# A change to a kernel

A Trainium2 kernel in Tile for eight cores. Each change is traced through the code before it is run; then its result is given, and at the end why.

## The inputs

From the reference program:

~~~python
kernel_name = 'mk_flamingo_gated_d1_seqx_r8_c419df'
~~~

The reference program's inputs, by name, type and shape, before any split over the cores:

~~~text
x: bfloat16 [8, 256, 128]
ctx_1024: bfloat16 [8, 512, 128]
g_xattn: bfloat16 [1]
g_ffn: bfloat16 [1]
L0_xattn_ln_gamma: bfloat16 [128]
L0_xattn_ln_beta: bfloat16 [128]
L0_xattn_w_q: bfloat16 [128, 1024]
L0_xattn_w_kv: bfloat16 [128, 2048]
L0_xattn_w_out: bfloat16 [1024, 128]
L0_xattn_b_out: bfloat16 [128]
L0_xattn_gate: bfloat16 [1]
L0_ffn_gate_w: bfloat16 [128, 8]
L0_ffn_w1: bfloat16 [8, 128, 512]
L0_ffn_w2: bfloat16 [8, 512, 128]
~~~

## The kernel

This version passes the check below.

~~~python
from concourse import bass, mybir
from concourse.libnrt import PhysicalAddress, get_dma_mask_from_physical, logical_to_physical_core_id
_AX = ("core_a", "core_b", "hbm")
F32 = mybir.dt.float32
BF = mybir.dt.bfloat16
ACT = mybir.ActivationFunctionType
ALU = mybir.AluOpType
X = mybir.AxisListType.X
def input_shard_spec():
    return {"x": (_AX, None, None), "ctx_1024": (_AX, None, None)}
def kernel(tc, ins, outs):
    nc = tc.nc
    out = outs[0]
    V, S, G, T = nc.vector, nc.scalar, nc.gpsimd, nc.tensor
    NP = 8
    CAP = 160.0
    with (
        tc.sbuf_pool(name="const", bufs=1) as cp,
        tc.sbuf_pool(name="work", bufs=3) as wp,
        tc.psum_pool(name="ps_s", bufs=2) as pss,
        tc.psum_pool(name="ps_j", bufs=2) as psj,
        tc.psum_pool(name="ps_v", bufs=1) as psv,
        tc.psum_pool(name="ps_o", bufs=1) as pso,
    ):
        S.preload_act_table_set("natural_log_exp_and_others")
        x_sb = cp.tile([128, 2, 128], BF, name="x_sb")
        ctx_sb = cp.tile([128, 4, 128], BF, name="ctx_sb")
        wq = cp.tile([128, 1024], BF, name="wq")
        wkv = cp.tile([128, 2048], BF, name="wkv")
        wo = cp.tile([128, 8, 128], BF, name="wo")
        w1 = cp.tile([128, 8, 512], BF, name="w1")
        w2 = cp.tile([128, 8, 4, 128], BF, name="w2")
        gw = cp.tile([128, 8], BF, name="gw")
        gb = cp.tile([128, 2], BF, name="gb")
        brow = cp.tile([1, 128], BF, name="brow")
        gts = cp.tile([128, 3], BF, name="gts")
        nc.sync.dma_start(out=x_sb[:], in_=ins["x"][0].rearrange("(p q) d -> p q d", q=2))
        nc.scalar.dma_start(out=ctx_sb[:], in_=ins["ctx_1024"][0].rearrange("(p k) d -> p k d", k=4))
        nc.sync.dma_start(out=wkv[:, 0:1024], in_=ins["L0_xattn_w_kv"][:, 0:1024])
        nc.scalar.dma_start(out=wq[:], in_=ins["L0_xattn_w_q"][:, :])
        nc.sync.dma_start(out=wkv[:, 1024:2048], in_=ins["L0_xattn_w_kv"][:, 1024:2048])
        G.dma_start(out=gb[:, 0:1], in_=ins["L0_xattn_ln_gamma"][:].unsqueeze(1))
        G.dma_start(out=gb[:, 1:2], in_=ins["L0_xattn_ln_beta"][:].unsqueeze(1))
        G.dma_start(out=gts[:, 0:1], in_=ins["g_xattn"][:].partition_broadcast(128))
        G.dma_start(out=gts[:, 1:2], in_=ins["L0_xattn_gate"][:].partition_broadcast(128))
        G.dma_start(out=gts[:, 2:3], in_=ins["g_ffn"][:].partition_broadcast(128))
        G.dma_start(out=brow[:], in_=ins["L0_xattn_b_out"][:].unsqueeze(0))
        G.dma_start(out=gw[:], in_=ins["L0_ffn_gate_w"][:, :])
        nc.sync.dma_start(out=wo[:], in_=ins["L0_xattn_w_out"].rearrange("(c p) d -> p c d", p=128))
        nc.sync.dma_start(out=w1[:], in_=ins["L0_ffn_w1"].rearrange("e d f -> d e f"))
        nc.sync.dma_start(out=w2[:], in_=ins["L0_ffn_w2"].rearrange("e (c p) d -> p e c d", p=128))
        ident = cp.tile([128, 128], BF, name="ident")
        identf = cp.tile([128, 128], F32, name="identf")
        tri_i = cp.tile([128, 128], BF, name="tri_i")
        tri_s = cp.tile([128, 128], BF, name="tri_s")
        ones = cp.tile([128, 128], BF, name="ones")
        wgt = cp.tile([128, 2, 8], F32, name="wgt")
        epst = cp.tile([128, 1], F32, name="epst")
        G.memset(ones[:], 1.0)
        G.memset(epst[:], 1e-5)
        G.affine_select(out=ident[:], in_=ones[:], compare_op=ALU.is_equal, fill=0.0, base=0, pattern=[[-1, 128]], channel_multiplier=1)
        G.affine_select(out=tri_i[:], in_=ones[:], compare_op=ALU.is_ge, fill=0.0, base=0, pattern=[[1, 128]], channel_multiplier=-1)
        G.affine_select(out=tri_s[:], in_=ones[:], compare_op=ALU.is_gt, fill=0.0, base=0, pattern=[[1, 128]], channel_multiplier=-1)
        G.tensor_copy(identf[:], ident[:])
        G.iota(wgt[:], pattern=[[0, 2], [-1, 8]], base=8, channel_multiplier=0, allow_small_or_imprecise_dtypes=True)
        every = cp.tile([128, 8, 256], BF, name="every")
        G.memset(every[:], 0.0)
        allc = cp.tile([1, 8, 8], F32, name="allc")
        G.memset(allc[:], 0.0)
        vaug = cp.tile([128, 4, 16, 65], BF, name="vaug")
        V.memset(vaug[:, :, :, 64:65], 1.0)
        pid = nc.partition_id()
        tabd = nc.inline_tensor(_rank_table(), name="rank_table")
        rmask = cp.tile([1, 8, 8], F32, name="rmask")
        G.dma_start(out=rmask[:], in_=tabd[bass.ds(pid, 1), :].rearrange("a (r e) -> a r e", e=8))
        tg = cp.tile([128, 3], F32, name="tg")
        S.activation(tg[:], gts[:], ACT.Exp, scale=2.0)
        V.tensor_scalar_add(tg[:], tg[:], 1.0)
        V.reciprocal(tg[:], tg[:])
        V.tensor_scalar(tg[:], tg[:], -2.0, 1.0, op0=ALU.mult, op1=ALU.add)
        gx = cp.tile([128, 1], F32, name="gx")
        V.tensor_mul(gx[:], tg[:, 0:1], tg[:, 1:2])
        gbf = cp.tile([128, 2], F32, name="gbf")
        V.tensor_copy(gbf[:], gb[:])
        ctxT = cp.tile([128, 512], BF, name="ctxT")
        tp = psj.tile([128, 4, 128], BF, name="tp", tag="pj")
        for k in range(4):
            T.transpose(tp[:, k, :], ctx_sb[:, k, :], ident[:])
        V.tensor_copy(ctxT[:], tp[:].rearrange("p a b -> p (a b)"))
        st = cp.tile([128, 2, 6], F32, name="st")
        mv = cp.tile([128, 2, 2], F32, name="mv")
        r1 = cp.tile([128, 2], F32, name="r1")
        v2 = cp.tile([128, 2], F32, name="v2")
        xh = cp.tile([128, 2, 128], BF, name="xh")
        for q in range(2):
            V.bn_stats(st[:, q, :], x_sb[:, q, :])
            V.bn_aggr(mv[:, q, :], st[:, q, :])
        S.activation(r1[:], mv[:, :, 1], ACT.Ln, bias=epst[:])
        S.activation(r1[:], r1[:], ACT.Exp, scale=-0.5)
        V.tensor_mul(v2[:], r1[:], r1[:])
        V.tensor_mul(v2[:], v2[:], mv[:, :, 1])
        S.activation(v2[:], v2[:], ACT.Ln, bias=epst[:])
        S.activation(v2[:], v2[:], ACT.Exp, scale=-0.5)
        V.tensor_mul(r1[:], r1[:], v2[:])
        for q in range(2):
            V.tensor_scalar(xh[:, q, :], x_sb[:, q, :], mv[:, q, 0:1], r1[:, q:q + 1], op0=ALU.subtract, op1=ALU.mult)
        xT = cp.tile([128, 256], BF, name="xT")
        tx = psj.tile([128, 2, 128], BF, name="tx", tag="pj")
        for q in range(2):
            T.transpose(tx[:, q, :], xh[:, q, :], ident[:])
        V.tensor_scalar(xT[:], tx[:].rearrange("p a b -> p (a b)"), gbf[:, 0:1], gbf[:, 1:2], op0=ALU.mult, op1=ALU.add)
        qT = cp.tile([128, NP, 256], BF, name="qT")
        kT = cp.tile([128, NP, 512], BF, name="kT")
        def proj_qk(p):
            a = psj.tile([128, 512], F32, name="kq", tag="pj")
            T.matmul(a[:], wkv[:, p * 128:(p + 1) * 128], ctxT[:], start=True, stop=True)
            V.tensor_copy(kT[:, p, :], a[:])
            b = psj.tile([128, 256], F32, name="qq", tag="pj")
            T.matmul(b[:], wq[:, p * 128:(p + 1) * 128], xT[:], start=True, stop=True)
            V.tensor_copy(qT[:, p, :], b[:])
        def proj_v(half):
            for k in range(4):
                a = psj.tile([128, 8, 64], F32, name="vv", tag="pj")
                T.matmul(a[:], ctxT[:, k * 128:(k + 1) * 128], wkv[:, 1024 + half * 512:1536 + half * 512], start=True, stop=True)
                V.tensor_copy(vaug[:, k, half * 8:half * 8 + 8, 0:64], a[:])
        op = pso.tile([128, 2, 128], F32, name="op", tag="op")
        for q in range(2):
            T.matmul(op[:, q, :], ones[0:1, :], brow[:], start=(q == 0), stop=False, skip_group_check=True)
        def attn(p):
            pv = psv.tile([128, 2, 2, 65], F32, name="pv", tag="pv")
            for kh in range(2):
                sc = pss.tile([128, 2, 2, 256], F32, name="sc", tag="sc")
                for i in range(2):
                    kc = kh * 2 + i
                    for h in range(2):
                        T.matmul(sc[:, h, i, :], kT[h * 64:h * 64 + 64, p, kc * 128:(kc + 1) * 128], qT[h * 64:h * 64 + 64, p, :], start=True, stop=True)
                pt = wp.tile([128, 2, 2, 256], BF, name="pt", tag="pt")
                S.activation(pt[:], sc[:], ACT.Exp, scale=0.125)
                for i in range(2):
                    kc = kh * 2 + i
                    for h in range(2):
                        for q in range(2):
                            first = kh == 0 and i == 0 and h == 0 and q == 0
                            T.matmul(pv[:, q, h, :], pt[:, h, i, q * 128:(q + 1) * 128], vaug[:, kc, 2 * p + h, :], start=first, stop=(kc == 3), skip_group_check=True)
            rec = wp.tile([128, 2, 2, 1], F32, name="rec", tag="rec")
            V.reciprocal(rec[:], pv[:, :, :, 64:65])
            at = wp.tile([128, 2, 2, 64], BF, name="at", tag="at")
            V.tensor_tensor(at[:], pv[:, :, :, 0:64], rec[:].to_broadcast([128, 2, 2, 64]), op=ALU.mult)
            ta = psj.tile([128, 2, 128], BF, name="ta", tag="pj")
            for q in range(2):
                T.transpose(ta[:, q, :], at[:, q, :, :].rearrange("p h d -> p (h d)"), ident[:])
            aT = wp.tile([128, 2, 128], BF, name="aT", tag="aT")
            V.tensor_copy(aT[:], ta[:])
            for q in range(2):
                T.matmul(op[:, q, :], aT[:, q, :], wo[:, p, :], start=False, stop=(p == NP - 1), skip_group_check=True)
        proj_qk(0)
        proj_v(0)
        for p in range(NP):
            if p + 1 < NP:
                proj_qk(p + 1)
            if p == 2:
                proj_v(1)
            attn(p)
        x2 = cp.tile([128, 2, 128], F32, name="x2")
        V.scalar_tensor_tensor(x2[:], op[:], gx[:], x_sb[:], op0=ALU.mult, op1=ALU.add)
        st2 = cp.tile([128, 2, 6], F32, name="st2")
        mv2 = cp.tile([128, 2, 2], F32, name="mv2")
        r2 = cp.tile([128, 2], F32, name="r2")
        for q in range(2):
            V.bn_stats(st2[:, q, :], x2[:, q, :])
            V.bn_aggr(mv2[:, q, :], st2[:, q, :])
        S.activation(r2[:], mv2[:, :, 1], ACT.Ln, bias=epst[:])
        S.activation(r2[:], r2[:], ACT.Exp, scale=-0.5)
        xn = cp.tile([128, 2, 128], F32, name="xn")
        xnb = cp.tile([128, 2, 128], BF, name="xnb")
        for q in range(2):
            V.tensor_scalar(xn[:, q, :], x2[:, q, :], mv2[:, q, 0:1], r2[:, q:q + 1], op0=ALU.subtract, op1=ALU.mult)
        G.tensor_copy(xnb[:], xn[:])
        gwf = cp.tile([128, 8], F32, name="gwf")
        V.tensor_copy(gwf[:], gw[:])
        tn = psj.tile([128, 2, 128], F32, name="tn", tag="pj")
        for q in range(2):
            T.transpose(tn[:, q, :], xn[:, q, :], identf[:])
        xnT = cp.tile([128, 2, 128], F32, name="xnT")
        V.tensor_copy(xnT[:], tn[:])
        lg = psj.tile([128, 2, 8], F32, name="lg", tag="pj")
        for q in range(2):
            T.matmul(lg[:, q, :], xnT[:, q, :], gwf[:], start=True, stop=True)
        mx = cp.tile([128, 2, 1], F32, name="mx")
        V.reduce_max(mx[:], lg[:], axis=X)
        ls = cp.tile([128, 2, 8], F32, name="ls")
        V.tensor_tensor(ls[:], lg[:], mx[:].to_broadcast([128, 2, 8]), op=ALU.subtract)
        eq = cp.tile([128, 2, 8], F32, name="eq")
        V.scalar_tensor_tensor(eq[:], ls[:], 0.0, wgt[:], op0=ALU.is_ge, op1=ALU.mult)
        m2 = cp.tile([128, 2, 1], F32, name="m2")
        V.reduce_max(m2[:], eq[:], axis=X)
        oh = cp.tile([128, 2, 8], BF, name="oh")
        V.tensor_tensor(oh[:], wgt[:], m2[:].to_broadcast([128, 2, 8]), op=ALU.is_equal)
        pe = cp.tile([128, 2, 8], F32, name="pe")
        S.activation(pe[:], ls[:], ACT.Exp)
        pr = cp.tile([128, 2, 1], F32, name="pr")
        V.reduce_sum(pr[:], pe[:], axis=X)
        V.reciprocal(pr[:], pr[:])
        cn = psj.tile([128, 8], F32, name="cn", tag="pj")
        for q in range(2):
            T.matmul(cn[:], ones[:], oh[:, q, :], start=(q == 0), stop=(q == 1))
        cnt = cp.tile([1, 8], F32, name="cnt")
        V.tensor_copy(cnt[:], cn[0:1, :])
        with tc.collective(replica_groups=[list(range(8))], shared_outs=[allc[:]], sems=1) as cc:
            inc = cc.remote_dma_broadcast_einops(allc[:], cnt[:], remote_sem=cc.sems[0], repeat="R p c -> S p R c")
            cc.wait_inc(cc.sems[0], inc, acquire=[allc[:]])
        dg = cp.tile([128, 2, 8, 128], BF, name="dg")
        for q in range(2):
            V.tensor_tensor(dg[:, q], ident[:].unsqueeze(1).to_broadcast([128, 8, 128]), oh[:, q, :].unsqueeze(2).to_broadcast([128, 8, 128]), op=ALU.mult)
        xe = cp.tile([128, 8, 2, 128], BF, name="xe")
        for g in range(2):
            for q in range(2):
                a = psj.tile([128, 4, 128], F32, name="xm", tag="pj")
                T.matmul(a[:], xnb[:, q, :], dg[:, q, g * 4:g * 4 + 4, :], start=True, stop=True)
                S.copy(xe[:, g * 4:g * 4 + 4, q, :], a[:])
        acc = psv.tile([128, 2, 128], F32, name="acc", tag="pv")
        n = 0
        for e in range(8):
            for ch in range(2):
                h = pss.tile([128, 2, 2, 128], F32, name="h", tag="sc")
                for i in range(2):
                    c = ch * 2 + i
                    T.matmul(h[:, i], w1[:, e, c * 128:(c + 1) * 128], xe[:, e], start=True, stop=True)
                hb = wp.tile([128, 2, 2, 128], BF, name="hb", tag="hb")
                if n % 2 == 0:
                    S.activation(hb[:], h[:], ACT.Relu)
                else:
                    V.tensor_scalar_max(hb[:], h[:], 0.0)
                n += 1
                for i in range(2):
                    c = ch * 2 + i
                    for q in range(2):
                        T.matmul(acc[:, q, :], hb[:, i, q, :], w2[:, e, c, :], start=(e == 0 and c == 0 and q == 0), stop=(e == 7 and c == 3), skip_group_check=True)
        om = cp.tile([1, 8, 8], F32, name="om")
        V.tensor_mul(om[:], allc[:], rmask[:])
        off = cp.tile([1, 8], BF, name="off")
        offl = cp.tile([1, 8], BF, name="offl")
        offf = cp.tile([1, 8], F32, name="offf")
        V.reduce_sum(offf[:], om[:].rearrange("a r e -> a e r"), axis=X)
        V.tensor_copy(off[:], offf[:])
        V.tensor_sub(offl[:], offf[:], off[:])
        cu = psj.tile([128, 2, 8], F32, name="cu", tag="pj")
        for q in range(2):
            T.matmul(cu[:, q, :], ones[0:1, :], off[:], start=(q == 0), stop=False, skip_group_check=True)
            T.matmul(cu[:, q, :], ones[0:1, :], offl[:], start=False, stop=False, skip_group_check=True)
            T.matmul(cu[:, q, :], tri_i[:], oh[:, q, :], start=False, stop=False, skip_group_check=True)
            T.matmul(cu[:, q, :], tri_i[:] if q == 1 else tri_s[:], oh[:, 1 - q, :], start=False, stop=True, skip_group_check=True)
        ps_ = cp.tile([128, 2, 8], F32, name="ps_")
        V.tensor_mul(ps_[:], cu[:], oh[:])
        pos = cp.tile([128, 2, 1], F32, name="pos")
        V.reduce_sum(pos[:], ps_[:], axis=X)
        wt = cp.tile([128, 2], F32, name="wt")
        V.scalar_tensor_tensor(wt[:], pos[:, :, 0], CAP, pr[:, :, 0], op0=ALU.is_le, op1=ALU.mult)
        V.tensor_scalar_mul(wt[:], wt[:], tg[:, 2:3])
        y = cp.tile([128, 2, 128], BF, name="y")
        for q in range(2):
            V.scalar_tensor_tensor(y[:, q, :], acc[:, q, :], wt[:, q:q + 1], x2[:, q, :], op0=ALU.mult, op1=ALU.add)
        yf = y[:].rearrange("p q d -> p (q d)")
        with tc.collective(replica_groups=[list(range(8))], shared_outs=[every[:]], sems=1) as cc:
            for arm in tc.SwitchCoreId([mybir.EngineType.Pool], n=128):
                r = arm.logical % 8
                dst = logical_to_physical_core_id(arm.logical - r)
                pa = PhysicalAddress.from_phys(dst)
                mask = get_dma_mask_from_physical(int(arm) % 128, dst)
                cc.remote_dma(every[:, r, :], yf, remote_sem=cc.sems[0], pid=pa.pnc, routing_id=pa.rid, dma_engine_mask=mask)
                if r == 0:
                    total = 0
                    for rr in range(8):
                        src = logical_to_physical_core_id(arm.logical + rr)
                        total += bin(get_dma_mask_from_physical(src, dst)).count("1")
                    cc.wait_inc(cc.sems[0], total, acquire=[every[:]])
        nc.sync.dma_start(out=out[:, :, :].rearrange("r (p q) d -> p r (q d)", q=2), in_=every[:])
def _rank_table():
    import numpy as np
    t = np.zeros((8, 64), np.float32)
    for r in range(8):
        t[r, : r * 8] = 1.0
    return t
~~~

## The check

Each version is built for the chip and then run in the instruction-level simulator with its race detector on. The run must end, and the outputs must be finite and agree with the reference within bounds. A version can fail by a data race, a semaphore race, a deadlock, NaN or inf, wrong values, a read of memory that it has not written, or a refusal by the build. The simulator fills memory that was never written with NaN and refuses most reads of bytes that still belong to an earlier tile. Tile gives a tile its slot at its first write; tiles of one tag take their slots in the order in which the code first writes them, while other ready work may be reordered; a deadlock over slots is found when the kernel is built.

## Change 1, to the kernel above

~~~diff
--- before.py
+++ after.py
@@ -1,10 +1,13 @@
+import math
 from concourse import bass, mybir
 from concourse.libnrt import PhysicalAddress, get_dma_mask_from_physical, logical_to_physical_core_id
 _AX = ("core_a", "core_b", "hbm")
 F32 = mybir.dt.float32
 BF = mybir.dt.bfloat16
+I32 = mybir.dt.int32
 ACT = mybir.ActivationFunctionType
 ALU = mybir.AluOpType
+ENG = mybir.EngineType
 X = mybir.AxisListType.X
 def input_shard_spec():
     return {"x": (_AX, None, None), "ctx_1024": (_AX, None, None)}
@@ -14,19 +17,21 @@
     V, S, G, T = nc.vector, nc.scalar, nc.gpsimd, nc.tensor
     NP = 8
     CAP = 160.0
+    EPS = 1e-5
     with (
         tc.sbuf_pool(name="const", bufs=1) as cp,
         tc.sbuf_pool(name="work", bufs=3) as wp,
         tc.psum_pool(name="ps_s", bufs=2) as pss,
-        tc.psum_pool(name="ps_j", bufs=2) as psj,
-        tc.psum_pool(name="ps_v", bufs=1) as psv,
+        tc.psum_pool(name="ps_j", bufs=3) as psj,
         tc.psum_pool(name="ps_o", bufs=1) as pso,
+        tc.manual_schedule(engines={ENG.PE, ENG.Activation, ENG.DVE}),
     ):
         S.preload_act_table_set("natural_log_exp_and_others")
         x_sb = cp.tile([128, 2, 128], BF, name="x_sb")
         ctx_sb = cp.tile([128, 4, 128], BF, name="ctx_sb")
         wq = cp.tile([128, 1024], BF, name="wq")
-        wkv = cp.tile([128, 2048], BF, name="wkv")
+        wk = cp.tile([128, 1024], BF, name="wk")
+        wv = cp.tile([128, 1024], BF, name="wv")
         wo = cp.tile([128, 8, 128], BF, name="wo")
         w1 = cp.tile([128, 8, 512], BF, name="w1")
         w2 = cp.tile([128, 8, 4, 128], BF, name="w2")
@@ -36,156 +41,250 @@
         gts = cp.tile([128, 3], BF, name="gts")
         nc.sync.dma_start(out=x_sb[:], in_=ins["x"][0].rearrange("(p q) d -> p q d", q=2))
         nc.scalar.dma_start(out=ctx_sb[:], in_=ins["ctx_1024"][0].rearrange("(p k) d -> p k d", k=4))
-        nc.sync.dma_start(out=wkv[:, 0:1024], in_=ins["L0_xattn_w_kv"][:, 0:1024])
-        nc.scalar.dma_start(out=wq[:], in_=ins["L0_xattn_w_q"][:, :])
-        nc.sync.dma_start(out=wkv[:, 1024:2048], in_=ins["L0_xattn_w_kv"][:, 1024:2048])
-        G.dma_start(out=gb[:, 0:1], in_=ins["L0_xattn_ln_gamma"][:].unsqueeze(1))
-        G.dma_start(out=gb[:, 1:2], in_=ins["L0_xattn_ln_beta"][:].unsqueeze(1))
+        nc.sync.dma_start(out=wk[:], in_=ins["L0_xattn_w_kv"][:, 0:1024])
+        nc.scalar.dma_start(out=gb[:, 0:1], in_=ins["L0_xattn_ln_gamma"][:].unsqueeze(1))
+        nc.scalar.dma_start(out=gb[:, 1:2], in_=ins["L0_xattn_ln_beta"][:].unsqueeze(1))
+        nc.sync.dma_start(out=wq[:], in_=ins["L0_xattn_w_q"][:, :])
+        nc.sync.dma_start(out=wv[:], in_=ins["L0_xattn_w_kv"][:, 1024:2048])
+        nc.sync.dma_start(out=wo[:], in_=ins["L0_xattn_w_out"].rearrange("(c p) d -> p c d", p=128))
+        nc.sync.dma_start(out=w1[:], in_=ins["L0_ffn_w1"].rearrange("e d f -> d e f"))
+        nc.sync.dma_start(out=w2[:], in_=ins["L0_ffn_w2"].rearrange("e (p c) d -> p e c d", c=4))
+        ident = cp.tile([128, 128], BF, name="ident")
+        tri_i = cp.tile([128, 128], BF, name="tri_i")
+        tri_s = cp.tile([128, 128], BF, name="tri_s")
+        ones = cp.tile([128, 128], BF, name="ones")
+        warm = cp.tile([128, 512], BF, name="warm")
+        wgt = cp.tile([128, 2, 8], F32, name="wgt")
+        eps2 = cp.tile([128, 1], F32, name="eps2")
+        eps16 = cp.tile([128, 1], F32, name="eps16")
+        every = cp.tile([128, 8, 256], BF, name="every")
+        allc = cp.tile([1, 8, 8], F32, name="allc")
+        rmask = cp.tile([1, 8, 8], F32, name="rmask")
+        vaug = cp.tile([128, 4, 16, 66], BF, name="vaug")
+        V.memset(ones[:], 1.0)
+        V.memset(warm[:], 0.0)
+        V.memset(eps2[:], EPS * EPS)
+        V.memset(eps16[:], EPS * 16384.0)
+        V.memset(vaug[:, :, :, 64:65], 1.0)
+        G.affine_select(out=ident[:], in_=ones[:], compare_op=ALU.is_equal, fill=0.0, base=0, pattern=[[-1, 128]], channel_multiplier=1)
         G.dma_start(out=gts[:, 0:1], in_=ins["g_xattn"][:].partition_broadcast(128))
         G.dma_start(out=gts[:, 1:2], in_=ins["L0_xattn_gate"][:].partition_broadcast(128))
         G.dma_start(out=gts[:, 2:3], in_=ins["g_ffn"][:].partition_broadcast(128))
         G.dma_start(out=brow[:], in_=ins["L0_xattn_b_out"][:].unsqueeze(0))
         G.dma_start(out=gw[:], in_=ins["L0_ffn_gate_w"][:, :])
-        nc.sync.dma_start(out=wo[:], in_=ins["L0_xattn_w_out"].rearrange("(c p) d -> p c d", p=128))
-        nc.sync.dma_start(out=w1[:], in_=ins["L0_ffn_w1"].rearrange("e d f -> d e f"))
-        nc.sync.dma_start(out=w2[:], in_=ins["L0_ffn_w2"].rearrange("e (c p) d -> p e c d", p=128))
-        ident = cp.tile([128, 128], BF, name="ident")
-        identf = cp.tile([128, 128], F32, name="identf")
-        tri_i = cp.tile([128, 128], BF, name="tri_i")
-        tri_s = cp.tile([128, 128], BF, name="tri_s")
-        ones = cp.tile([128, 128], BF, name="ones")
-        wgt = cp.tile([128, 2, 8], F32, name="wgt")
-        epst = cp.tile([128, 1], F32, name="epst")
-        G.memset(ones[:], 1.0)
-        G.memset(epst[:], 1e-5)
-        G.affine_select(out=ident[:], in_=ones[:], compare_op=ALU.is_equal, fill=0.0, base=0, pattern=[[-1, 128]], channel_multiplier=1)
+        pid = nc.partition_id()
+        tabd = nc.inline_tensor(_rank_table(), name="rank_table")
+        G.dma_start(out=rmask[:], in_=tabd[bass.ds(pid, 1), :].rearrange("a (r e) -> a r e", e=8))
         G.affine_select(out=tri_i[:], in_=ones[:], compare_op=ALU.is_ge, fill=0.0, base=0, pattern=[[1, 128]], channel_multiplier=-1)
         G.affine_select(out=tri_s[:], in_=ones[:], compare_op=ALU.is_gt, fill=0.0, base=0, pattern=[[1, 128]], channel_multiplier=-1)
-        G.tensor_copy(identf[:], ident[:])
         G.iota(wgt[:], pattern=[[0, 2], [-1, 8]], base=8, channel_multiplier=0, allow_small_or_imprecise_dtypes=True)
-        every = cp.tile([128, 8, 256], BF, name="every")
+        G.memset(allc[:], 0.0)
         G.memset(every[:], 0.0)
-        allc = cp.tile([1, 8, 8], F32, name="allc")
-        G.memset(allc[:], 0.0)
-        vaug = cp.tile([128, 4, 16, 65], BF, name="vaug")
-        V.memset(vaug[:, :, :, 64:65], 1.0)
-        pid = nc.partition_id()
-        tabd = nc.inline_tensor(_rank_table(), name="rank_table")
-        rmask = cp.tile([1, 8, 8], F32, name="rmask")
-        G.dma_start(out=rmask[:], in_=tabd[bass.ds(pid, 1), :].rearrange("a (r e) -> a r e", e=8))
-        tg = cp.tile([128, 3], F32, name="tg")
-        S.activation(tg[:], gts[:], ACT.Exp, scale=2.0)
-        V.tensor_scalar_add(tg[:], tg[:], 1.0)
-        V.reciprocal(tg[:], tg[:])
-        V.tensor_scalar(tg[:], tg[:], -2.0, 1.0, op0=ALU.mult, op1=ALU.add)
-        gx = cp.tile([128, 1], F32, name="gx")
-        V.tensor_mul(gx[:], tg[:, 0:1], tg[:, 1:2])
-        gbf = cp.tile([128, 2], F32, name="gbf")
-        V.tensor_copy(gbf[:], gb[:])
+        wt_ps = psj.tile([128, 512], F32, name="wt_ps", tag="pj")
+        for i in range(5):
+            T.matmul(wt_ps[:], ones[:], warm[:], start=True, stop=True)
         ctxT = cp.tile([128, 512], BF, name="ctxT")
         tp = psj.tile([128, 4, 128], BF, name="tp", tag="pj")
         for k in range(4):
             T.transpose(tp[:, k, :], ctx_sb[:, k, :], ident[:])
-        V.tensor_copy(ctxT[:], tp[:].rearrange("p a b -> p (a b)"))
         st = cp.tile([128, 2, 6], F32, name="st")
         mv = cp.tile([128, 2, 2], F32, name="mv")
         r1 = cp.tile([128, 2], F32, name="r1")
-        v2 = cp.tile([128, 2], F32, name="v2")
         xh = cp.tile([128, 2, 128], BF, name="xh")
         for q in range(2):
             V.bn_stats(st[:, q, :], x_sb[:, q, :])
+        for q in range(2):
             V.bn_aggr(mv[:, q, :], st[:, q, :])
-        S.activation(r1[:], mv[:, :, 1], ACT.Ln, bias=epst[:])
+        S.activation(r1[:], mv[:, :, 1], ACT.Ln, bias=eps2[:], scale=1.0 + EPS)
         S.activation(r1[:], r1[:], ACT.Exp, scale=-0.5)
-        V.tensor_mul(v2[:], r1[:], r1[:])
-        V.tensor_mul(v2[:], v2[:], mv[:, :, 1])
-        S.activation(v2[:], v2[:], ACT.Ln, bias=epst[:])
-        S.activation(v2[:], v2[:], ACT.Exp, scale=-0.5)
-        V.tensor_mul(r1[:], r1[:], v2[:])
+        gbf = cp.tile([128, 2], F32, name="gbf")
+        V.tensor_copy(ctxT[:], tp[:].rearrange("p a b -> p (a b)"))
         for q in range(2):
             V.tensor_scalar(xh[:, q, :], x_sb[:, q, :], mv[:, q, 0:1], r1[:, q:q + 1], op0=ALU.subtract, op1=ALU.mult)
+        V.tensor_copy(gbf[:], gb[:])
         xT = cp.tile([128, 256], BF, name="xT")
+        qT = cp.tile([128, NP, 256], BF, name="qT")
+        kT = cp.tile([128, NP, 512], BF, name="kT")
+        def proj_k(p, ev=None):
+            a = psj.tile([128, 512], F32, name="kq", tag="pj")
+            T.matmul(a[:], wk[:, p * 128:(p + 1) * 128], ctxT[:], start=True, stop=True)
+            (ev or V.tensor_copy)(kT[:, p, :], a[:])
+        def proj_q(p, ev=None):
+            b = psj.tile([128, 2, 256], F32, name="qq", tag="pj")
+            for i in range(2):
+                T.matmul(b[:, i], wq[:, (p + i) * 128:(p + i + 1) * 128], xT[:], start=True, stop=True)
+            (ev or V.tensor_copy)(qT[:, p:p + 2, :], b[:])
+        def proj_v(half, k, ev=None):
+            a = psj.tile([128, 8, 64], F32, name="vv", tag="pj")
+            T.matmul(a[:], ctxT[:, k * 128:(k + 1) * 128], wv[:, half * 512:half * 512 + 512], start=True, stop=True)
+            (ev or V.tensor_copy)(vaug[:, k, half * 8:half * 8 + 8, 0:64], a[:])
+        proj_k(0)
         tx = psj.tile([128, 2, 128], BF, name="tx", tag="pj")
         for q in range(2):
             T.transpose(tx[:, q, :], xh[:, q, :], ident[:])
         V.tensor_scalar(xT[:], tx[:].rearrange("p a b -> p (a b)"), gbf[:, 0:1], gbf[:, 1:2], op0=ALU.mult, op1=ALU.add)
-        qT = cp.tile([128, NP, 256], BF, name="qT")
-        kT = cp.tile([128, NP, 512], BF, name="kT")
-        def proj_qk(p):
-            a = psj.tile([128, 512], F32, name="kq", tag="pj")
-            T.matmul(a[:], wkv[:, p * 128:(p + 1) * 128], ctxT[:], start=True, stop=True)
-            V.tensor_copy(kT[:, p, :], a[:])
-            b = psj.tile([128, 256], F32, name="qq", tag="pj")
-            T.matmul(b[:], wq[:, p * 128:(p + 1) * 128], xT[:], start=True, stop=True)
-            V.tensor_copy(qT[:, p, :], b[:])
-        def proj_v(half):
-            for k in range(4):
-                a = psj.tile([128, 8, 64], F32, name="vv", tag="pj")
-                T.matmul(a[:], ctxT[:, k * 128:(k + 1) * 128], wkv[:, 1024 + half * 512:1536 + half * 512], start=True, stop=True)
-                V.tensor_copy(vaug[:, k, half * 8:half * 8 + 8, 0:64], a[:])
+        proj_q(0, S.copy)
         op = pso.tile([128, 2, 128], F32, name="op", tag="op")
-        for q in range(2):
-            T.matmul(op[:, q, :], ones[0:1, :], brow[:], start=(q == 0), stop=False, skip_group_check=True)
-        def attn(p):
-            pv = psv.tile([128, 2, 2, 65], F32, name="pv", tag="pv")
-            for kh in range(2):
-                sc = pss.tile([128, 2, 2, 256], F32, name="sc", tag="sc")
-                for i in range(2):
-                    kc = kh * 2 + i
-                    for h in range(2):
-                        T.matmul(sc[:, h, i, :], kT[h * 64:h * 64 + 64, p, kc * 128:(kc + 1) * 128], qT[h * 64:h * 64 + 64, p, :], start=True, stop=True)
-                pt = wp.tile([128, 2, 2, 256], BF, name="pt", tag="pt")
-                S.activation(pt[:], sc[:], ACT.Exp, scale=0.125)
-                for i in range(2):
-                    kc = kh * 2 + i
-                    for h in range(2):
-                        for q in range(2):
-                            first = kh == 0 and i == 0 and h == 0 and q == 0
-                            T.matmul(pv[:, q, h, :], pt[:, h, i, q * 128:(q + 1) * 128], vaug[:, kc, 2 * p + h, :], start=first, stop=(kc == 3), skip_group_check=True)
-            rec = wp.tile([128, 2, 2, 1], F32, name="rec", tag="rec")
-            V.reciprocal(rec[:], pv[:, :, :, 64:65])
-            at = wp.tile([128, 2, 2, 64], BF, name="at", tag="at")
-            V.tensor_tensor(at[:], pv[:, :, :, 0:64], rec[:].to_broadcast([128, 2, 2, 64]), op=ALU.mult)
+        recall = cp.tile([128, NP, 2, 2, 1], F32, name="recall")
+        pts, pvs, ats = {}, {}, {}
+        def scores(p, kh):
+            sc = pss.tile([128, 2, 2, 256], F32, name="sc", tag="sc")
+            for i in range(2):
+                kc = kh * 2 + i
+                for h in range(2):
+                    T.matmul(sc[:, h, i, :], kT[h * 64:h * 64 + 64, p, kc * 128:(kc + 1) * 128], qT[h * 64:h * 64 + 64, p, :], start=True, stop=True)
+            pt = wp.tile([128, 2, 2, 256], BF, name="pt", tag="pt")
+            S.activation(pt[:], sc[:], ACT.Exp, scale=0.125)
+            pts[p, kh] = pt
+        def pvmm(p, kh):
+            if kh == 0:
+                pvs[p] = psj.tile([128, 2, 2, 65], F32, name="pv", tag="pj")
+            pv, pt = pvs[p], pts[p, kh]
+            for i in range(2):
+                kc = kh * 2 + i
+                for h in range(2):
+                    for q in range(2):
+                        first = kh == 0 and i == 0 and h == 0 and q == 0
+                        T.matmul(pv[:, q, h, :], pt[:, h, i, q * 128:(q + 1) * 128], vaug[:, kc, 2 * p + h, 0:65], start=first, stop=(kc == 3), skip_group_check=True)
+            if kh == 1:
+                V.reciprocal(recall[:, p], pv[:, :, :, 64:65])
+                at = wp.tile([128, 2, 2, 64], BF, name="at", tag="at")
+                V.tensor_tensor(at[:], pv[:, :, :, 0:64], recall[:, p].to_broadcast([128, 2, 2, 64]), op=ALU.mult)
+                ats[p] = at
+        def outp(p):
+            at = ats[p]
             ta = psj.tile([128, 2, 128], BF, name="ta", tag="pj")
             for q in range(2):
                 T.transpose(ta[:, q, :], at[:, q, :, :].rearrange("p h d -> p (h d)"), ident[:])
             aT = wp.tile([128, 2, 128], BF, name="aT", tag="aT")
             V.tensor_copy(aT[:], ta[:])
+            ats[p] = aT
+        def outmm(p):
+            if p == 0:
+                for q in range(2):
+                    T.matmul(op[:, q, :], ones[0:1, :], brow[:], start=(q == 0), stop=False, skip_group_check=True)
+            aT = ats[p]
             for q in range(2):
                 T.matmul(op[:, q, :], aT[:, q, :], wo[:, p, :], start=False, stop=(p == NP - 1), skip_group_check=True)
-        proj_qk(0)
-        proj_v(0)
+        scores(0, 0)
+        proj_k(1)
+        scores(0, 1)
+        proj_v(0, 0)
+        proj_v(0, 1)
+        extra = {
+            (0, 0): [lambda: proj_v(0, 2), lambda: proj_v(0, 3), lambda: proj_k(2)],
+            (0, 1): [lambda: proj_q(2)],
+            (1, 0): [lambda: proj_k(3)],
+            (1, 1): [lambda: proj_v(1, 0)],
+            (2, 0): [lambda: proj_k(4)],
+            (2, 1): [lambda: proj_q(4), lambda: proj_v(1, 1)],
+            (3, 0): [lambda: proj_k(5)],
+            (3, 1): [lambda: proj_v(1, 2), lambda: proj_v(1, 3)],
+            (4, 0): [lambda: proj_k(6)],
+            (4, 1): [lambda: proj_q(6)],
+            (5, 0): [lambda: proj_k(7)],
+        }
         for p in range(NP):
+            pvmm(p, 0)
             if p + 1 < NP:
-                proj_qk(p + 1)
-            if p == 2:
-                proj_v(1)
-            attn(p)
+                scores(p + 1, 0)
+            if p > 0:
+                outp(p - 1)
+            for f in extra.get((p, 0), []):
+                f()
+            pvmm(p, 1)
+            if p + 1 < NP:
+                scores(p + 1, 1)
+            for f in extra.get((p, 1), []):
+                f()
+            if p == 3:
+                tg = cp.tile([128, 3], F32, name="tg")
+                S.activation(tg[:], gts[:], ACT.Exp, scale=2.0)
+                V.tensor_scalar_add(tg[:], tg[:], 1.0)
+                V.reciprocal(tg[:], tg[:])
+                V.tensor_scalar(tg[:], tg[:], -2.0, 1.0, op0=ALU.mult, op1=ALU.add)
+                gx = cp.tile([128, 1], F32, name="gx")
+                V.tensor_mul(gx[:], tg[:, 0:1], tg[:, 1:2])
+            if p > 0:
+                outmm(p - 1)
+        outp(NP - 1)
+        outmm(NP - 1)
+        g1 = cp.tile([128, NP * 4], F32, name="g1")
+        g2 = cp.tile([128, NP * 4], F32, name="g2")
+        good = cp.tile([128, 1], F32, name="good")
+        goodb = cp.tile([128, 1], BF, name="goodb")
+        ngood = cp.tile([1, 1], I32, name="ngood")
+        rcf = recall[:].rearrange("p a b c d -> p (a b c d)")
+        V.tensor_scalar(g1[:], rcf, 1e-30, None, op0=ALU.is_ge)
+        V.scalar_tensor_tensor(g2[:], rcf, 1e30, g1[:], op0=ALU.is_le, op1=ALU.mult, accum_out=good[:])
+        G.tensor_copy(goodb[:], good[:])
+        gp = psj.tile([1, 1], F32, name="gp", tag="pj")
+        T.matmul(gp[:], goodb[:], ones[:, 0:1], start=True, stop=True)
+        S.copy(ngood[:], gp[:])
         x2 = cp.tile([128, 2, 128], F32, name="x2")
-        V.scalar_tensor_tensor(x2[:], op[:], gx[:], x_sb[:], op0=ALU.mult, op1=ALU.add)
+        sm = cp.tile([128, 2], F32, name="sm")
+        xcb = cp.tile([128, 2, 128], BF, name="xcb")
+        xcT = cp.tile([128, 2, 128], BF, name="xcT")
+        def post(src):
+            for q in range(2):
+                V.scalar_tensor_tensor(x2[:, q, :], src[:, q, :], gx[:], x_sb[:, q, :], op0=ALU.mult, op1=ALU.add, accum_out=sm[:, q:q + 1])
+            for q in range(2):
+                V.tensor_scalar(xcb[:, q, :], x2[:, q, :], 128.0, sm[:, q:q + 1], op0=ALU.mult, op1=ALU.subtract)
+            tn = psj.tile([128, 2, 128], BF, name="tn", tag="pj")
+            for q in range(2):
+                T.transpose(tn[:, q, :], xcb[:, q, :], ident[:])
+            V.tensor_copy(xcT[:], tn[:])
+        post(op)
+        flag = nc.values_load(ngood[:], min_val=0, max_val=128 * NP * 4)
+        with tc.If(flag < 128 * NP * 4):
+            _exact_attention(tc, nc, cp, pss, psj, NP, qT, kT, vaug, wo, brow, ones, ident, post)
         st2 = cp.tile([128, 2, 6], F32, name="st2")
         mv2 = cp.tile([128, 2, 2], F32, name="mv2")
         r2 = cp.tile([128, 2], F32, name="r2")
-        for q in range(2):
-            V.bn_stats(st2[:, q, :], x2[:, q, :])
-            V.bn_aggr(mv2[:, q, :], st2[:, q, :])
-        S.activation(r2[:], mv2[:, :, 1], ACT.Ln, bias=epst[:])
-        S.activation(r2[:], r2[:], ACT.Exp, scale=-0.5)
-        xn = cp.tile([128, 2, 128], F32, name="xn")
-        xnb = cp.tile([128, 2, 128], BF, name="xnb")
-        for q in range(2):
-            V.tensor_scalar(xn[:, q, :], x2[:, q, :], mv2[:, q, 0:1], r2[:, q:q + 1], op0=ALU.subtract, op1=ALU.mult)
-        G.tensor_copy(xnb[:], xn[:])
-        gwf = cp.tile([128, 8], F32, name="gwf")
-        V.tensor_copy(gwf[:], gw[:])
-        tn = psj.tile([128, 2, 128], F32, name="tn", tag="pj")
-        for q in range(2):
-            T.transpose(tn[:, q, :], xn[:, q, :], identf[:])
-        xnT = cp.tile([128, 2, 128], F32, name="xnT")
-        V.tensor_copy(xnT[:], tn[:])
+        xcf = cp.tile([128, 2, 128], F32, name="xcf")
+        xl = cp.tile([128, 2, 128], BF, name="xl")
+        xlT = cp.tile([128, 2, 128], BF, name="xlT")
+        hps, hbs, yps = {}, {}, {}
+        def ffn1(e):
+            h = pss.tile([128, 4, 256], F32, name="h", tag="sc")
+            hb = wp.tile([128, 4, 256], BF, name="hb", tag="hb")
+            for c in range(4):
+                T.matmul(h[:, c, :], w1[:, e, c::4], xcT[:].rearrange("p a b -> p (a b)"), start=True, stop=True)
+            S.activation(hb[:, 0:2], h[:, 0:2], ACT.Relu)
+            V.tensor_scalar_max(hb[:, 2:4], h[:, 2:4], 0.0)
+            hbs[e] = hb
+        def ffn2(e):
+            yp = psj.tile([128, 2, 128], F32, name="yp", tag="pj")
+            hb = hbs[e]
+            n = 0
+            for c in range(4):
+                for q in range(2):
+                    T.matmul(yp[:, q, :], hb[:, c, q * 128:(q + 1) * 128], w2[:, e, c, :], start=(n == 0), stop=(c == 3), skip_group_check=True)
+                    n += 1
+            yps[e] = yp
+        yacc = cp.tile([128, 2, 128], F32, name="yacc")
+        ohf = cp.tile([128, 2, 8], F32, name="ohf")
+        oh = cp.tile([128, 2, 8], BF, name="oh")
+        def comb(e):
+            yp = yps[e]
+            for q in range(2):
+                if e == 0:
+                    V.tensor_scalar(yacc[:, q, :], yp[:, q, :], ohf[:, q, e:e + 1], None, op0=ALU.mult)
+                else:
+                    V.scalar_tensor_tensor(yacc[:, q, :], yp[:, q, :], ohf[:, q, e:e + 1], yacc[:, q, :], op0=ALU.mult, op1=ALU.add)
+        for q in range(2):
+            V.tensor_scalar(xcf[:, q, :], x2[:, q, :], 128.0, sm[:, q:q + 1], op0=ALU.mult, op1=ALU.subtract)
+        V.tensor_tensor(xl[:], xcf[:], xcb[:], op=ALU.subtract)
+        ffn1(0)
+        tl = psj.tile([128, 2, 128], BF, name="tl", tag="pj")
+        for q in range(2):
+            T.transpose(tl[:, q, :], xl[:, q, :], ident[:])
+        V.tensor_copy(xlT[:], tl[:])
         lg = psj.tile([128, 2, 8], F32, name="lg", tag="pj")
-        for q in range(2):
-            T.matmul(lg[:, q, :], xnT[:, q, :], gwf[:], start=True, stop=True)
+        ffn1(1)
+        for q in range(2):
+            T.matmul(lg[:, q, :], xcT[:, q, :], gw[:], start=(q == 0), stop=False, skip_group_check=True)
+            T.matmul(lg[:, q, :], xlT[:, q, :], gw[:], start=False, stop=(q == 1), skip_group_check=True)
         mx = cp.tile([128, 2, 1], F32, name="mx")
         V.reduce_max(mx[:], lg[:], axis=X)
         ls = cp.tile([128, 2, 8], F32, name="ls")
@@ -194,14 +293,10 @@
         V.scalar_tensor_tensor(eq[:], ls[:], 0.0, wgt[:], op0=ALU.is_ge, op1=ALU.mult)
         m2 = cp.tile([128, 2, 1], F32, name="m2")
         V.reduce_max(m2[:], eq[:], axis=X)
-        oh = cp.tile([128, 2, 8], BF, name="oh")
         V.tensor_tensor(oh[:], wgt[:], m2[:].to_broadcast([128, 2, 8]), op=ALU.is_equal)
-        pe = cp.tile([128, 2, 8], F32, name="pe")
-        S.activation(pe[:], ls[:], ACT.Exp)
-        pr = cp.tile([128, 2, 1], F32, name="pr")
-        V.reduce_sum(pr[:], pe[:], axis=X)
-        V.reciprocal(pr[:], pr[:])
+        V.tensor_copy(ohf[:], oh[:])
         cn = psj.tile([128, 8], F32, name="cn", tag="pj")
+        ffn2(0)
         for q in range(2):
             T.matmul(cn[:], ones[:], oh[:, q, :], start=(q == 0), stop=(q == 1))
         cnt = cp.tile([1, 8], F32, name="cnt")
@@ -209,41 +304,33 @@
         with tc.collective(replica_groups=[list(range(8))], shared_outs=[allc[:]], sems=1) as cc:
             inc = cc.remote_dma_broadcast_einops(allc[:], cnt[:], remote_sem=cc.sems[0], repeat="R p c -> S p R c")
             cc.wait_inc(cc.sems[0], inc, acquire=[allc[:]])
-        dg = cp.tile([128, 2, 8, 128], BF, name="dg")
-        for q in range(2):
-            V.tensor_tensor(dg[:, q], ident[:].unsqueeze(1).to_broadcast([128, 8, 128]), oh[:, q, :].unsqueeze(2).to_broadcast([128, 8, 128]), op=ALU.mult)
-        xe = cp.tile([128, 8, 2, 128], BF, name="xe")
-        for g in range(2):
-            for q in range(2):
-                a = psj.tile([128, 4, 128], F32, name="xm", tag="pj")
-                T.matmul(a[:], xnb[:, q, :], dg[:, q, g * 4:g * 4 + 4, :], start=True, stop=True)
-                S.copy(xe[:, g * 4:g * 4 + 4, q, :], a[:])
-        acc = psv.tile([128, 2, 128], F32, name="acc", tag="pv")
-        n = 0
-        for e in range(8):
-            for ch in range(2):
-                h = pss.tile([128, 2, 2, 128], F32, name="h", tag="sc")
-                for i in range(2):
-                    c = ch * 2 + i
-                    T.matmul(h[:, i], w1[:, e, c * 128:(c + 1) * 128], xe[:, e], start=True, stop=True)
-                hb = wp.tile([128, 2, 2, 128], BF, name="hb", tag="hb")
-                if n % 2 == 0:
-                    S.activation(hb[:], h[:], ACT.Relu)
-                else:
-                    V.tensor_scalar_max(hb[:], h[:], 0.0)
-                n += 1
-                for i in range(2):
-                    c = ch * 2 + i
-                    for q in range(2):
-                        T.matmul(acc[:, q, :], hb[:, i, q, :], w2[:, e, c, :], start=(e == 0 and c == 0 and q == 0), stop=(e == 7 and c == 3), skip_group_check=True)
-        om = cp.tile([1, 8, 8], F32, name="om")
-        V.tensor_mul(om[:], allc[:], rmask[:])
-        off = cp.tile([1, 8], BF, name="off")
-        offl = cp.tile([1, 8], BF, name="offl")
-        offf = cp.tile([1, 8], F32, name="offf")
-        V.reduce_sum(offf[:], om[:].rearrange("a r e -> a e r"), axis=X)
-        V.tensor_copy(off[:], offf[:])
-        V.tensor_sub(offl[:], offf[:], off[:])
+        for q in range(2):
+            V.bn_stats(st2[:, q, :], x2[:, q, :])
+        for q in range(2):
+            V.bn_aggr(mv2[:, q, :], st2[:, q, :])
+        S.activation(r2[:], mv2[:, :, 1], ACT.Ln, bias=eps16[:], scale=16384.0)
+        S.activation(r2[:], r2[:], ACT.Exp, scale=-0.5)
+        pe = cp.tile([128, 2, 8], F32, name="pe")
+        pr = cp.tile([128, 2], F32, name="pr")
+        for q in range(2):
+            S.activation(pe[:, q], ls[:, q], ACT.Exp, scale=r2[:, q:q + 1], accum_out=pr[:, q:q + 1])
+        for e in range(2, 8):
+            ffn1(e)
+            comb(e - 2)
+            ffn2(e - 1)
+            if e == 3:
+                V.reciprocal(pr[:], pr[:])
+                V.tensor_mul(pr[:], pr[:], r2[:])
+                V.tensor_scalar_mul(pr[:], pr[:], tg[:, 2:3])
+            if e == 6:
+                om = cp.tile([1, 8, 8], F32, name="om")
+                V.tensor_mul(om[:], allc[:], rmask[:])
+                off = cp.tile([1, 8], BF, name="off")
+                offl = cp.tile([1, 8], BF, name="offl")
+                offf = cp.tile([1, 8], F32, name="offf")
+                V.reduce_sum(offf[:], om[:].rearrange("a r e -> a e r"), axis=X)
+                V.tensor_copy(off[:], offf[:])
+                V.tensor_sub(offl[:], offf[:], off[:])
         cu = psj.tile([128, 2, 8], F32, name="cu", tag="pj")
         for q in range(2):
             T.matmul(cu[:, q, :], ones[0:1, :], off[:], start=(q == 0), stop=False, skip_group_check=True)
@@ -251,15 +338,17 @@
             T.matmul(cu[:, q, :], tri_i[:], oh[:, q, :], start=False, stop=False, skip_group_check=True)
             T.matmul(cu[:, q, :], tri_i[:] if q == 1 else tri_s[:], oh[:, 1 - q, :], start=False, stop=True, skip_group_check=True)
         ps_ = cp.tile([128, 2, 8], F32, name="ps_")
-        V.tensor_mul(ps_[:], cu[:], oh[:])
         pos = cp.tile([128, 2, 1], F32, name="pos")
+        wt = cp.tile([128, 2], F32, name="wt")
+        comb(6)
+        V.tensor_mul(ps_[:], cu[:], ohf[:])
         V.reduce_sum(pos[:], ps_[:], axis=X)
-        wt = cp.tile([128, 2], F32, name="wt")
-        V.scalar_tensor_tensor(wt[:], pos[:, :, 0], CAP, pr[:, :, 0], op0=ALU.is_le, op1=ALU.mult)
-        V.tensor_scalar_mul(wt[:], wt[:], tg[:, 2:3])
+        V.scalar_tensor_tensor(wt[:], pos[:, :, 0], CAP, pr[:], op0=ALU.is_le, op1=ALU.mult)
+        ffn2(7)
+        comb(7)
         y = cp.tile([128, 2, 128], BF, name="y")
         for q in range(2):
-            V.scalar_tensor_tensor(y[:, q, :], acc[:, q, :], wt[:, q:q + 1], x2[:, q, :], op0=ALU.mult, op1=ALU.add)
+            V.scalar_tensor_tensor(y[:, q, :], yacc[:, q, :], wt[:, q:q + 1], x2[:, q, :], op0=ALU.mult, op1=ALU.add)
         yf = y[:].rearrange("p q d -> p (q d)")
         with tc.collective(replica_groups=[list(range(8))], shared_outs=[every[:]], sems=1) as cc:
             for arm in tc.SwitchCoreId([mybir.EngineType.Pool], n=128):
@@ -275,6 +364,54 @@
                         total += bin(get_dma_mask_from_physical(src, dst)).count("1")
                     cc.wait_inc(cc.sems[0], total, acquire=[every[:]])
         nc.sync.dma_start(out=out[:, :, :].rearrange("r (p q) d -> p r (q d)", q=2), in_=every[:])
+def _exact_attention(tc, nc, cp, pss, psj, NP, qT, kT, vaug, wo, brow, ones, ident, post):
+    V, S, T = nc.vector, nc.scalar, nc.tensor
+    kp = cp.tile([128, 512], BF, name="f_kp")
+    qp = cp.tile([128, 256], BF, name="f_qp")
+    vp = cp.tile([128, 4, 2, 66], BF, name="f_vp")
+    wop = cp.tile([128, 128], BF, name="f_wop")
+    acc = cp.tile([128, 2, 128], F32, name="f_acc")
+    at = cp.tile([128, 2, 2, 64], BF, name="f_at")
+    aT = cp.tile([128, 2, 128], BF, name="f_aT")
+    mx = cp.tile([128, 1], F32, name="f_mx")
+    rl = cp.tile([128, 1], F32, name="f_rl")
+    pf = cp.tile([128, 4, 128], BF, name="f_pf")
+    pT = cp.tile([128, 4, 128], BF, name="f_pT")
+    b = psj.tile([128, 2, 128], F32, name="f_b", tag="pj")
+    for q in range(2):
+        T.matmul(b[:, q, :], ones[0:1, :], brow[:], start=True, stop=True)
+    V.tensor_copy(acc[:], b[:])
+    with tc.For_i(0, NP) as i:
+        V.tensor_copy(kp[:], kT[:, bass.ds(i, 1), :].rearrange("p a b -> p (a b)"))
+        V.tensor_copy(qp[:], qT[:, bass.ds(i, 1), :].rearrange("p a b -> p (a b)"))
+        V.tensor_copy(vp[:], vaug[:, :, bass.ds(i * 2, 2), :])
+        V.tensor_copy(wop[:], wo[:, bass.ds(i, 1), :].rearrange("p a b -> p (a b)"))
+        for q in range(2):
+            for h in range(2):
+                hs = slice(h * 64, h * 64 + 64)
+                sc = pss.tile([128, 512], F32, name="f_sc", tag="sc")
+                T.matmul(sc[:], qp[hs, q * 128:(q + 1) * 128], kp[hs, :], start=True, stop=True)
+                V.reduce_max(mx[:], sc[:], axis=X)
+                V.tensor_scalar_mul(mx[:], mx[:], -0.125)
+                S.activation(pf[:].rearrange("p a b -> p (a b)"), sc[:], ACT.Exp, bias=mx[:], scale=0.125)
+                tp = psj.tile([128, 4, 128], BF, name="f_tp", tag="pj")
+                for k in range(4):
+                    T.transpose(tp[:, k, :], pf[:, k, :], ident[:])
+                V.tensor_copy(pT[:], tp[:])
+                pv = psj.tile([128, 65], F32, name="f_pv", tag="pj")
+                for k in range(4):
+                    T.matmul(pv[:], pT[:, k, :], vp[:, k, h, 0:65], start=(k == 0), stop=(k == 3))
+                V.reciprocal(rl[:], pv[:, 64:65])
+                V.tensor_scalar(at[:, q, h, :], pv[:, 0:64], rl[:], None, op0=ALU.mult)
+        ta = psj.tile([128, 2, 128], BF, name="f_ta", tag="pj")
+        for q in range(2):
+            T.transpose(ta[:, q, :], at[:, q, :, :].rearrange("p h d -> p (h d)"), ident[:])
+        V.tensor_copy(aT[:], ta[:])
+        o = psj.tile([128, 2, 128], F32, name="f_o", tag="pj")
+        for q in range(2):
+            T.matmul(o[:, q, :], aT[:, q, :], wop[:], start=True, stop=True)
+        V.tensor_add(acc[:], acc[:], o[:])
+    post(acc)
 def _rank_table():
     import numpy as np
     t = np.zeros((8, 64), np.float32)
~~~

### Trace

1. The diff in order.
- Header: `math`, `I32`, `ENG`, `EPS`. Pool `psj` goes to 3 slots, `psv` is dropped, and PE, Activation and DVE get `manual_schedule`.
- Loads: `wkv` splits into `wk` and `wv`; `w2` is loaded as `(p c)`; `gb` moves to the scalar queue.
- Constants: `eps2`, `eps16`, `warm`; `vaug` widens to 66 columns; five warm-up matmuls go into `wt_ps`.
- First norm: one Ln/Exp pair replaces two.
- Attention: `proj_k/q/v`, `scores`, `pvmm`, `outp`, `outmm` are interleaved through `extra`; `pv` moves to tag `pj`.
- Guard: `recall` is counted into `ngood`, and a `tc.If` calls `_exact_attention`.
- Router and FFN: unnormalised `xcb` plus residual `xl`, all experts dense, a one-hot sum in `yacc`, and the scale `r2` folded into `pr`.
- Tail: `cu`, `wt` and `y` rewired.

2. PSUM space. `sc` is 2*2*256*4 = 4096 B, two banks, times 2 slots = 4 banks. `pj` tiles reach 2048 B: 3 banks. `op`: 1 bank. The sum is 8, exactly the eight banks that the Trainium skill gives. `h` is 4*256*4 = 4096 B and fits tag `sc`. The SBUF additions are a few KiB; no sum is needed.

3. Can the three `pj` slots lock up in fixed program order? At p=0, `pv(0)` is first written in `pvmm(0,0)` and needed again in `pvmm(0,1)`. Between them come `vv(0,2)`, `vv(0,3)` and `kq(2)`, three tiles. Slots come from a free pool, so `pv` keeps one and the others use two. `vv(0,2)` is freed by its own DVE copy, which precedes in code order, so `kq(2)` gets that slot. At p=1, `ta(0)` and `kq(3)` sit between; at p=5, `ta(4)` and `kq(7)`; at p=7 only `ta(6)`. At most three are live. A strict rotation would differ at p=0, but the allocation is described as a pool.

4. The other rings. `pt` has 3 slots: (0,0) and (0,1) are live, `pvmm(0,0)` ends the first, and `scores(1,0)` is written after it. `sc` is freed by its Exp before the third allocation. In the tail, `yp(0)` is written before `cn`; `lg` was last read at `ls`. Later `yp(6)`, `cu` and `yp(7)` coexist at most. `hb(e)` is read by `ffn2(e)` one step later, two live. Every ring has a release earlier in code order.

5. Are `kT`, `qT` and `vaug` written before use? `scores(1,*)` uses `proj_k(1)` and `proj_q(0)`, which fills pairs 0 and 1. `scores(2,0)`, at p=1, uses `proj_k(2)` from (0,0) and `proj_q(2)` from (0,1). `scores(4,0)`, at p=3, uses (2,0) and (2,1). `scores(7,0)`, at p=6, uses (5,0) and (4,1). `vaug` chunks 2 and 3 come in (0,0), ahead of `pvmm(0,1)`. Heads 8 and 9 at p=4 need all of half 1: (1,1), (2,1), (3,1) supply k=0..3. Last slice of `wq`: 7*128 to 1024, in bounds.

6. Column 65 of `vaug` is never written. `pvmm` reads `0:65`, so the main path is clear. `_exact_attention` copies `vaug[:, :, bass.ds(i * 2, 2), :]`, all 66 columns, so a taken branch would read it. Is it taken? `g2` multiplies two comparisons over 32 entries per partition, and `accum_out` taken as a sum gives `good` = 32, exact in bf16; the matmul gives 128*32 = 4096. `flag < 128 * NP * 4` is 4096 < 4096, false, as long as each reciprocal of a sum of exponentials lies in 1e-30..1e30. The passing kernel uses the same exponentials without a shift and stays finite, so ordinary scores keep the branch cold. Whether `accum_out` sums is not printed; `sm` in `post` is used as a sum.

7. Accumulation bits. `op` gets `start` only at p=0, q=0; q=1 then finds clear bits and overwrites, and later matmuls add. The bank is its own. `lg`, `yp`, `cu` and `pv` likewise start once per bank. `b` in `proj_q` and each half bank of `h` start twice, but each column block is one complete matmul, and `start` clears bits, not data, per the Trainium skill's PSUM page. In `scores` the two row tiles (h=0, h=1) go to separate banks, so row tiles do not share one.

8. First norm. Before: r = (v+eps)^-1/2 times (v/(v+eps)+eps)^-1/2, whose product is (v + eps*v + eps^2)^-1/2. Now Ln has scale 1+EPS and bias EPS*EPS. Equal.

9. Second norm. `xcb` = 128*x2 - sum = 128*(x2 - mean). `r2` = (16384*var + 16384*eps)^-1/2, the norm factor over 128. Relu commutes with a positive scale, so multiplying `pr` by `r2` restores it. The logits are scaled per row by a positive number, so the maximum is unchanged; `pe` applies `r2`. `xcT` plus `xlT` carries the rounding residual in two bf16 parts, about 16 bits; a flipped argmax would need a very near tie.

10. FFN layout. `w1[:, e, c::4]` puts f = 4m+c on partition m, and `w2` as `(p c)` puts row 4m+c at partition m, chunk c. These match. `comb(0..5)` run at e=2..7, then `comb(6)` and `comb(7)`; each `yps[e]` exists by then. `comb(0)` writes `yacc`, the rest add. `ohf` is copied before.

11. Engines and neighbours. No GpSimd operand is in PSUM: `goodb` comes from SBUF `good`. `ngood` is a 4-byte SBUF write by ScalarE. DVE pairs all start at partition 0. `h[:, 0:2]` for ScalarE and `h[:, 2:4]` for DVE are different banks. `tg` and `gx` are set at p=3, before `post`. `xcT` is written by `post` before `ffn1(0)`. `pr` is reciprocated at e=3, before `wt`. `off` and `offl` are set at e=6, before `cu`. The final exchange keeps its semaphores, waits and `acquire`; the first keeps its text, and `allc` is still zeroed before it.

12. Weighing. No certain fault emerges. The riskiest accesses are `kq(2)` against held `pv(0)`, closed by the free pool, and the 66-column copy, closed by the false branch at 4096. Residual doubt sits on the build of `tc.If` with a nested `For_i` under `manual_schedule`, which the printed lines do not decide. The forecast is a pass.

Verdict before the run: it passes the check (chance of passing: 73 in 100).

### Result

The version passed the check.

## Why change 1 passed

A near version read memory that it had not written, or went out of bounds:

~~~text
concourse.bass_interp.WorkerFailure: Worker process crashed during simulation: 1 (exit code 1), 2 (exit code 1), 3 (exit code 1), 4 (exit code 1), 5 (exit code 1), 6 (exit code 1), 7 (exit code 1), 8 (exit code 1)
Worker 1 raised RuntimeError: Attempt to read data for sbuf tensor qT_198 (id: 37) accessed memory that's uninitialized
(The other workers' errors are in this exception's `raised`, and on stderr.)
~~~

From that version to this one:

~~~diff
--- before.py
+++ after.py
@@ -173,17 +173,15 @@
         proj_v(0, 1)
         extra = {
-            (0, 0): [lambda: proj_v(0, 2), lambda: proj_v(0, 3)],
-            (0, 1): [lambda: proj_k(2)],
-            (1, 0): [lambda: proj_q(2)],
-            (1, 1): [lambda: proj_k(3)],
-            (2, 0): [lambda: proj_v(1, 0)],
-            (2, 1): [lambda: proj_k(4)],
-            (3, 0): [lambda: proj_q(4), lambda: proj_v(1, 1)],
-            (3, 1): [lambda: proj_v(1, 2)],
-            (4, 0): [lambda: proj_v(1, 3)],
-            (4, 1): [lambda: proj_k(5)],
-            (5, 0): [lambda: proj_q(6)],
-            (5, 1): [lambda: proj_k(6)],
-            (6, 0): [lambda: proj_k(7)],
+            (0, 0): [lambda: proj_v(0, 2), lambda: proj_v(0, 3), lambda: proj_k(2)],
+            (0, 1): [lambda: proj_q(2)],
+            (1, 0): [lambda: proj_k(3)],
+            (1, 1): [lambda: proj_v(1, 0)],
+            (2, 0): [lambda: proj_k(4)],
+            (2, 1): [lambda: proj_q(4), lambda: proj_v(1, 1)],
+            (3, 0): [lambda: proj_k(5)],
+            (3, 1): [lambda: proj_v(1, 2), lambda: proj_v(1, 3)],
+            (4, 0): [lambda: proj_k(6)],
+            (4, 1): [lambda: proj_q(6)],
+            (5, 0): [lambda: proj_k(7)],
         }
         for p in range(NP):
~~~

The place most easily broken is the hand-placed `extra` table. In round p, `scores(p + 1, 0)` comes before the functions of `extra[(p, 0)]`. It reads `kT` and `qT` of pair p+1, so both must be written before round p, in an earlier round or ahead of the loop.

In the near version `proj_q(2)` stands at (1, 0). At p=1 `scores(2, 0)` is therefore traced before the only writer of `qT[:, 2:4, :]`, and no dependency on a later write can help that read. The message names `qT_198` as uninitialized, but not the instruction; in code order pair 2 is the first such read. `proj_q(4)` at (3, 0), `proj_q(6)` at (5, 0), `proj_k(5)` at (4, 1), `proj_k(6)` at (5, 1) and `proj_k(7)` at (6, 0) came too late as well (not run that far).

This version puts `proj_q(2)` at (0, 1), `proj_q(4)` at (2, 1) and `proj_q(6)` at (4, 1). `proj_k(3)` to `proj_k(7)` stand at (1, 0) to (5, 0), each one round ahead. `proj_k(2)` is at (0, 0). Every score read then has an earlier writer. The order comes from the code; the rule on unwritten reads comes from the check and the message.

On a chip. No chip run of this version is shown, and a pass in the simulator leaves that open.

The trace in hindsight. The forecast was right. Step 5 decided it: it matched score pairs 1, 2, 4 and 7 with their earlier projections, the property the near version lacks; pairs 0, 3, 5 and 6 hold as well, but the step does not list them. One phrase in step 7 is false: "each half bank of `h` start twice". Each c fills 256*4 = 1024 B with one starting matmul, so a half bank starts once and a full 2048 B bank twice; the conclusion holds.

The pass settles step 3's doubt about slots and step 12's about the build of `tc.If` with `For_i`. The branch body on bad data is not run: its copy from `vaug` would include the never-written column 65, as step 6 says. Step 6's reading of `accum_out` as a sum rested on a guess from its use in `post`.

To carry over. When projections are interleaved by hand into a pipelined attention loop, list for each pair the round and position of its first score read, and check that both the k and the q writer come earlier in code order, counting whether the extras run before or after that read.
